# A change to a kernel

A Trainium2 kernel in Tile. Each change is traced through the code before it is run; then its result is given, and at the end why.

## The inputs

The reference program's inputs, by name, type and shape:

~~~text
x: float32 [16, 48, 48, 96]
L0_conv_in_proj_w: float32 [384, 96]
L0_conv_conv_w: float32 [3, 3, 1, 192]
L0_conv_conv_b: float32 [192]
L0_conv_x_proj_w: float32 [4, 38, 192]
L0_conv_dt_proj_w: float32 [4, 192, 6]
L0_conv_dt_proj_b: float32 [4, 192]
L0_conv_A_log: float32 [4, 192, 16]
L0_conv_Ds: float32 [4, 192]
L0_conv_out_proj_w: float32 [96, 192]
L0_conv_e1_w: float32 [384, 192]
L0_conv_e1_b: float32 [384]
L0_conv_bn1_g: float32 [384]
L0_conv_bn1_b: float32 [384]
L0_conv_bn1_m: float32 [384]
L0_conv_bn1_v: float32 [384]
L0_conv_e2_w: float32 [3, 3, 1, 384]
L0_conv_e2_b: float32 [384]
L0_conv_bn2_g: float32 [384]
L0_conv_bn2_b: float32 [384]
L0_conv_bn2_m: float32 [384]
L0_conv_bn2_v: float32 [384]
L0_conv_e3_w: float32 [96, 384]
L0_conv_e3_b: float32 [96]
L0_conv_se1_w: float32 [48, 96]
L0_conv_se1_b: float32 [48]
L0_conv_se2_w: float32 [96, 48]
L0_conv_se2_b: float32 [96]
L0_ffn_W1: float32 [384, 96]
L0_ffn_b1: float32 [384]
L0_ffn_W2: float32 [96, 384]
L0_ffn_b2: float32 [96]
L1_conv_in_proj_w: float32 [384, 96]
L1_conv_conv_w: float32 [192, 1, 3, 3]
L1_conv_conv_b: float32 [192]
L1_conv_x_proj_w: float32 [4, 38, 192]
L1_conv_dt_proj_w: float32 [4, 192, 6]
L1_conv_dt_proj_b: float32 [4, 192]
L1_conv_A_logs: float32 [768, 16]
L1_conv_Ds: float32 [768]
L1_conv_out_norm_g: float32 [192]
L1_conv_out_norm_b: float32 [192]
L1_conv_out_proj_w: float32 [96, 192]
L1_ffn_W1: float32 [384, 96]
L1_ffn_b1: float32 [384]
L1_ffn_W2: float32 [96, 384]
L1_ffn_b2: float32 [96]
~~~

## The kernel

This version passes the check below.

~~~python
import collections
import inspect
import itertools
from contextlib import ExitStack
import numpy as np
import concourse.bass as bass
import concourse.tile as tile
from concourse import mybir
from concourse._compat import with_exitstack
from concourse.masks import make_identity
F32 = mybir.dt.float32
F16 = mybir.dt.float16
F8 = mybir.dt.float8e5
AF = mybir.ActivationFunctionType
ALU = mybir.AluOpType
AX = mybir.AxisListType
NB = 16
HW = 48
L = HW * HW
DM = 96
DI = 192
NS = 16
DR = 6
NT = L // 128
HID = 384
PW = HW + 2
SUB = 384
CH = 2 * SUB
NCH = L // CH
ND = 32
NG = 4
GROUPS = NS // NG
STEPS = 2 * NCH * 12 * GROUPS
SPARE = 1.0
_P = np.arange(128)
KK = np.stack([np.zeros(128, int), (_P >= 64).astype(int), np.ones(128, int)])
DD = np.stack([_P, 128 + _P % 64, _P])
DB = 128 + _P % 64
class Pack:
    def __init__(self):
        self.at, self.n, self.parts = {}, 0, []
    def add(self, name, a):
        a = np.asarray(a)
        a = a.reshape(a.shape[0], -1)
        self.at[name] = (self.n, a.shape[1], a.shape[0])
        self.n += a.shape[1]
        self.parts.append(a)
    def array(self):
        out = np.zeros((128, self.n), np.float32)
        for (at, width, rows), a in zip(self.at.values(), self.parts):
            out[:rows, at : at + width] = a
        return out
def pack_scan(pk, t, in_proj_w, conv_w, conv_b, x_proj_w, dt_proj_w, dt_proj_b, a_log, ds, out_w):
    wt = in_proj_w.T
    pk.add(t + "wxa", wt[:, :128])
    pk.add(t + "wxb", wt[:, DB])
    pk.add(t + "wza", wt[:, DI : DI + 128])
    pk.add(t + "wzb", wt[:, DI + 128 :])
    pairs = np.zeros((128, 6), np.float32)
    pairs[:64, :3], pairs[64:, :3], pairs[:64, 3:] = conv_w[128:, 0::3], conv_w[128:, 1::3], conv_w[128:, 2::3]
    pk.add(t + "cw", np.concatenate([conv_w[:128], pairs], 1))
    pk.add(t + "cb", np.stack([conv_b[:128], conv_b[DB]], 1))
    wbc = np.zeros((128, 3, 4, NS, 2), np.float32)
    wdt = np.zeros((128, 3, 4, DR), np.float32)
    dtw = np.zeros((4, DR, 2, 3, 128), np.float32)
    vec = np.zeros((128, 2, 3), np.float32)
    dsv = np.zeros((128, 2, 3), np.float32)
    al = np.zeros((ND, NG, 2, 3, 4, GROUPS), np.float32)
    for pair in range(2):
        for j in range(3):
            k = 2 * pair + KK[j]
            rows = x_proj_w[k, :, DD[j]]
            for kk in range(2):
                on = KK[j] == kk
                wdt[on, j, 2 * pair + kk] = rows[on, :DR]
                wbc[on, j, 2 * pair + kk, :, 0] = rows[on, DR : DR + NS]
                wbc[on, j, 2 * pair + kk, :, 1] = rows[on, DR + NS :]
                dtw[2 * pair + kk, :, pair, j, on] = dt_proj_w[k, DD[j]][on]
            vec[:, pair, j] = dt_proj_b[k, DD[j]]
            dsv[:, pair, j] = ds[k, DD[j]]
            rates = a_log[k, DD[j]].reshape(4, ND, GROUPS, NG)
            al[:, :, pair, j] = rates.transpose(1, 3, 0, 2)
    pk.add(t + "wbc", wbc)
    pk.add(t + "wdt", wdt)
    pk.add(t + "dtw", dtw.reshape(4 * DR, -1))
    pk.add(t + "dtb", vec)
    pk.add(t + "ds", dsv)
    pk.add(t + "al", al.reshape(128, -1))
    pk.add(t + "owa", out_w.T[:128])
    pk.add(t + "owb", out_w.T[128:])
def cols(v, n=3):
    return np.asarray(v).reshape(n, 128).T
def folds():
    return np.repeat(np.eye(ND, dtype=np.float32), NG, 0)
def sub(ap):
    return ap.rearrange("p (q f) -> p q f", f=SUB)
def img(ap, w=HW):
    return ap.rearrange("p (h w) -> p h w", w=w)
def swapped(ap):
    return ap.rearrange("p (w h) -> p h w", h=HW)
NQ = L // SUB
PQ = SUB // HW
TQ = SUB // 128
class Net:
    def __init__(self, ctx, tc, wpack, at, b2, ffw):
        self.tc, self.nc = tc, tc.nc
        nc = self.nc
        pool = lambda name, **kw: ctx.enter_context(tc.tile_pool(name=name, **kw))
        self.const = pool("const", bufs=1)
        self.dram = pool("dram", bufs=1, space=bass.MemoryType.DRAM)
        self.small = pool("small", bufs=2)
        self.sw = pool("sw", bufs=2)
        self.ps = pool("ps", bufs=2, space=bass.MemoryType.PSUM)
        self.psy = pool("psy", bufs=1, space=bass.MemoryType.PSUM)
        self.big = pool("big", bufs=6)
        self.one = pool("one", bufs=1)
        self.work = pool("work", bufs=2)
        self.pq = pool("pq", bufs=2, space=bass.MemoryType.PSUM)
        self.w = self.const.tile([128, wpack.shape[1]], F32, name="wpack_sb")
        self.at = at
        half = wpack.shape[1] // 2
        nc.sync.dma_start(self.w[:, :half], wpack[:, :half])
        nc.scalar.dma_start(self.w[:, half:], wpack[:, half:])
        self.ident = self.const.tile([128, 128], F32, name="ident")
        make_identity(nc, self.ident)
        self.ones = self.const.tile([128, 1], F32, name="ones")
        nc.vector.memset(self.ones, 1.0)
        self.centre = self.const.tile([128, 4, DI], F32, name="centre")
        nc.vector.memset(self.centre, -1.0 / DI)
        nc.vector.memset(self.centre[64:, 1, :], 0.0)
        nc.vector.memset(self.centre[:64, 2, :], 0.0)
        for k, n, at in ((0, slice(0, 128), 0), (1, slice(0, 64), 128), (2, slice(64, 128), 128), (3, slice(0, 128), 0)):
            c = self.centre[n, k, at : at + n.stop - n.start]
            nc.vector.tensor_tensor(c, c, self.ident[n, n], ALU.add)
        self.ident16 = self.const.tile([128, 128], F16, name="ident16")
        nc.vector.tensor_copy(self.ident16, self.ident)
        self.ones16 = self.const.tile([128, 128], F16, name="ones16")
        nc.vector.memset(self.ones16, 0.0)
        nc.vector.memset(self.ones16[:1, :], 1.0)
        self.eps = {}
        for e in (1e-6, 1e-5):
            self.eps[e] = self.const.tile([128, 1], F32, name=f"eps{len(self.eps)}")
            nc.vector.memset(self.eps[e], e)
        self.a, self.skip = {}, {}
        for t in ("l0", "l1"):
            a = self.const.tile([128, 2 * 12 * GROUPS], F32, name=t + "_a")
            nc.scalar.activation(a, self.get(t + "al"), AF.Exp)
            nc.vector.tensor_scalar_mul(a, a, -1.0)
            self.a[t] = a
            d = self.small.tile([128, 3], F32, name="dsum")
            dv = self.get(t + "ds")
            nc.vector.tensor_tensor(d, dv[:, 0:3], dv[:, 3:6], ALU.add)
            self.skip[t] = self.const.tile([128, 3, 128], F32, name=t + "_skip")
            for j in range(3):
                nc.vector.tensor_scalar_mul(self.skip[t][:, j, :], self.ident, d[:, j : j + 1])
        self.bn = {}
        for t, bias in (("bn1", "e1b"), ("bn2", "e2b")):
            s = self.const.tile([128, 3], F32, name=t + "_s")
            nc.scalar.activation(s, self.get(t + "v"), AF.Sqrt, bias=self.eps[1e-5])
            nc.vector.reciprocal(s, s)
            nc.vector.tensor_tensor(s, s, self.get(t + "g"), ALU.mult)
            b = self.const.tile([128, 3], F32, name=t + "_b")
            nc.vector.tensor_tensor(b, self.get(bias), self.get(t + "m"), ALU.subtract)
            nc.vector.tensor_tensor(b, b, s, ALU.mult)
            nc.vector.tensor_tensor(b, b, self.get(t + "b"), ALU.add)
            self.bn[t] = (s, b)
        self.ow1 = {}
        for v, name in (("g", "ong"), ("b", "onb")):
            for i, half in enumerate("ab"):
                n = (128, 64)[i]
                o = self.const.tile([n, DM], F32, name=f"ow{half}{v}")
                nc.vector.tensor_scalar_mul(o, self.get("l1ow" + half), self.get(name)[:n, i : i + 1])
                self.ow1[v, half] = o
        self.ff = {}
        for i, t in enumerate(("l0", "l1")):
            st = self.bigt([128, HID + 3 * DM], "st")
            nc.sync.dma_start(st, ffw[:, i])
            w8 = self.const.tile([128, HID + 3 * DM], F8, name=t + "_w8")
            nc.vector.tensor_copy(w8, st, saturate=False)
            b8 = self.small.tile([128, 3], F8, name="b8")
            nc.vector.tensor_copy(b8, self.get(t + "b1"), saturate=False)
            b1 = self.const.tile([128, 3], F32, name=t + "_b1")
            nc.vector.tensor_copy(b1, b8)
            b2s = self.bigt([128, DM], "b2s")
            nc.scalar.dma_start(b2s, b2[i : i + 1, :].broadcast_to([128, DM]))
            b28 = self.bigt([128, DM], "b28", F8)
            nc.vector.tensor_copy(b28, b2s, saturate=False)
            b2q = self.const.tile([128, TQ * DM], F16, name=t + "_b2")
            for k in range(TQ):
                nc.vector.tensor_copy(b2q[:, k * DM : (k + 1) * DM], b28)
            self.ff[t] = (w8, b1, b2q)
        self.taps = {}
        twice = self.bigt([128, 128], "twice")
        for i in range(2):
            nc.vector.tensor_tensor(
                twice[:, 64 * i : 64 * i + 64], self.ident[:, :64], self.ident[:, 64:], ALU.add
            )
        for name, w, at, of, n in (
            ("l0a", "l0cw", 0, self.ident, 9),
            ("l0b", "l0cw", 9, twice, 6),
            ("l1a", "l1cw", 0, self.ident, 9),
            ("l1b", "l1cw", 9, twice, 6),
            ("e0", "e2w", 0, self.ident, 9),
            ("e1", "e2w", 9, self.ident, 9),
            ("e2", "e2w", 18, self.ident, 9),
        ):
            dg = self.one.tile([128, 9, 128], F32, name="dg")
            nc.vector.memset(dg, 0.0)
            for k in range(n):
                nc.vector.tensor_scalar_mul(dg[:, k, :], of, self.get(w)[:, at + k : at + k + 1])
            d = self.dram.tile([128, 9 * 128], F32, name="taps_" + name)
            nc.sync.dma_start(d, dg.rearrange("p k m -> p (k m)"))
            self.taps[name] = d
        self.load = {"gp": 0.0, "ve": 0.0}
        self.s = []
        for i in range(2):
            d = lambda name, shape: self.dram.tile(shape, F32, name=f"{name}_{i}")
            self.s.append(
                {
                    "x": d("x", [128, NT * DM]),
                    "xt": d("xt", [DM, L]),
                    "u": [d(f"u{j}", [128, L]) for j in range(3)],
                    "y": [d(f"y{j}", [128, L]) for j in range(3)],
                    "bc": d("bc", [4 * NS, NCH * 2 * CH]),
                    "dd": {(p, j): d(f"dd{p}{j}", [128, NCH * 2 * CH]) for p in range(2) for j in range(3)},
                }
            )
    def get(self, name):
        at, width, rows = self.at[name]
        return self.w[:rows, at : at + width]
    def bigt(self, shape, name, dt=F32):
        return self.big.tile(shape, dt, name=name, tag="big")
    def pst(self, name="pst"):
        return self.pq.tile([128, 512], F32, name=name, tag="pq")
    def piped(self, n, weight, *stages, by=2):
        vals = [None] * n
        n2 = n // by
        assert n2 * by == n
        for t in range(n2 + len(stages) - 1):
            for k in reversed(range(len(stages))):
                for q in range(by * (t - k), by * (t - k + 1)) if 0 <= t - k < n2 else ():
                    vals[q] = stages[k](q, vals[q])
            yield weight
    def columns(self, weight, put, *terms, by=2):
        nc = self.nc
        def product(q, _):
            o = self.pst()
            for k, (w, y) in enumerate(terms):
                y = y(q) if callable(y) else img(y[:, q * SUB : (q + 1) * SUB])
                nc.tensor.matmul(
                    img(o[: w.shape[1], :SUB]), lhsT=w, rhs=y, start=(k == 0), stop=(k == len(terms) - 1)
                )
            return o
        yield from self.piped(NQ, weight, product, put, by=by)
    def gp(self, us):
        self.load["gp"] += us
    def ve(self, us):
        self.load["ve"] += us
    def norm(self, x, eps):
        nc = self.nc
        m = self.small.tile([128, NT], F32, name="m")
        nc.vector.tensor_reduce(m, x, AX.X, ALU.add)
        nc.vector.tensor_scalar_mul(m, m, -1.0 / DM)
        self.ve(2.4)
        yield 1
        xm = self.bigt([128, NT, DM], "xm")
        for i in range(NT):
            nc.scalar.activation(xm[:, i, :], x[:, i, :], AF.Identity, bias=m[:, i : i + 1])
            if i % 3 == 2:
                yield 0.8
        sq = self.bigt([128, NT, DM], "sq")
        for i in range(2):
            at = slice(i * NT // 2, (i + 1) * NT // 2)
            nc.scalar.activation(sq[:, at], xm[:, at], AF.Square)
            yield 0.8
        s = self.small.tile([128, NT], F32, name="s")
        nc.vector.tensor_reduce(s, sq, AX.X, ALU.add)
        self.ve(2)
        yield 1
        nc.scalar.activation(s, s, AF.Sqrt, bias=self.eps[eps], scale=1.0 / DM)
        yield 1.5
        r = self.small.tile([128, NT], F32, name="r")
        nc.vector.reciprocal(r, s)
        yield 1
        for i in range(NT):
            nc.scalar.activation(xm[:, i, :], xm[:, i, :], AF.Identity, scale=r[:, i : i + 1])
            if i % 3 == 2:
                yield 0.8
        return xm
    def channels_first(self, xn, dt, name):
        nc = self.nc
        xt = self.bigt([DM, L], name, dt)
        def turned(q, _):
            p = self.pst()
            for i in range(TQ):
                nc.tensor.transpose(p[:DM, i * 128 : (i + 1) * 128], xn[:, TQ * q + i, :], self.ident)
            return p
        def put(q, p):
            out = xt[:, q * SUB : (q + 1) * SUB]
            if dt == F32:
                nc.scalar.copy(out, p[:DM, :SUB])
            else:
                nc.scalar.activation(out, p[:DM, :SUB], AF.Identity, saturate=False)
        yield from self.piped(NQ, 0.9, turned, put)
        return xt
    def padded(self, name):
        nc = self.nc
        p = self.bigt([128, PW * PW], name)
        nc.gpsimd.memset(p[:, : PW + 1], 0.0)
        sides = p[:, PW - 2 : PW - 2 + PW * (PW - 1)].rearrange("p (r w) -> p r w", w=PW)
        nc.gpsimd.memset(sides[:, :, 0:3], 0.0)
        nc.gpsimd.memset(p[:, PW * (PW - 1) :], 0.0)
        return p
    def inside(self, p, q, x=1):
        return img(p, PW)[:, 1 + PQ * q : 1 + PQ + PQ * q, x : x + HW]
    def diagonals(self, name):
        dg = self.one.tile([128, 9, 128], F32, name="dg")
        self.nc.sync.dma_start(dg.rearrange("p k m -> p (k m)"), self.taps[name])
        return dg
    def conv(self, p, dg, put, half=False):
        nc = self.nc
        if half:
            taps = [(k, 0, 128) for k in range(3)] + [(k, 2, 64) for k in range(3)]
        else:
            taps = [(*divmod(k, 3), 128) for k in range(9)]
        last = None
        for q in range(NQ):
            o = self.pst()
            for k, (i, j, n) in enumerate(taps):
                nc.tensor.matmul(
                    img(o[:, :SUB]),
                    lhsT=dg[:n, k, :],
                    rhs=img(p[:n], PW)[:, PQ * q + i : PQ * q + i + PQ, j : j + HW],
                    start=(k == 0),
                    stop=(k == len(taps) - 1),
                )
                if k == 2 and last is not None:
                    put(q - 1, last)
                if k % 3 == 2:
                    yield 0.95
            last = o
        yield 0.5
        put(NQ - 1, last)
        yield 0.8
    def before(self, t, s, x):
        nc = self.nc
        xn = yield from self.norm(x, 1e-6)
        xt = yield from self.channels_first(xn, F32, "xt")
        nc.sync.dma_start(s["xt"], xt)
        u = [None] * 3
        cb = self.get(t + "cb")
        for name, half in (("wxa", "a"), ("wxb", "b")):
            dg = self.diagonals(t + half)
            p = self.padded(name)
            def pixels(q, o):
                if half == "a":
                    nc.scalar.copy(self.inside(p, q), img(o[:, :SUB]))
                else:
                    nc.scalar.copy(self.inside(p[:64], q), img(o[:64, :SUB]))
                    nc.scalar.copy(self.inside(p[64:], q, 0), img(o[64:, :SUB]))
            yield from self.columns(0.9 if half == "a" else 1.2, pixels, (self.get(t + name), xt))
            if half == "a":
                u[0] = self.bigt([128, L], "u0")
                def put(q, o):
                    nc.scalar.activation(
                        u[0][:, q * SUB : (q + 1) * SUB], o[:, :SUB], AF.Identity, bias=cb[:, 0:1]
                    )
                yield from self.conv(p, dg, put)
                nc.scalar.activation(u[0], u[0], AF.Silu)
                yield 2
                nc.sync.dma_start(s["u"][0], u[0])
                u[2] = self.bigt([128, L], "u2")
                for i in range(3):
                    at = slice(i * HW // 3, (i + 1) * HW // 3)
                    nc.scalar.copy(swapped(u[2])[:, at], img(u[0])[:, at])
                    yield 1
                nc.sync.dma_start(s["u"][2], u[2])
            else:
                u[1] = self.bigt([128, L], "u1")
                def put(q, o):
                    nc.scalar.activation(
                        u[1][:64, q * SUB : (q + 1) * SUB], o[:64, :SUB], AF.Identity, bias=cb[:64, 1:2]
                    )
                    nc.scalar.activation(
                        swapped(u[1][64:])[:, PQ * q : PQ * q + PQ, :],
                        img(o[64:, :SUB]),
                        AF.Identity,
                        bias=cb[64:, 1:2],
                    )
                yield from self.conv(p, dg, put, True)
                nc.scalar.activation(u[1], u[1], AF.Silu)
                yield 2
                nc.sync.dma_start(s["u"][1], u[1])
        wbc = self.get(t + "wbc").rearrange("p (j m) -> p j m", j=3)
        wdt = self.get(t + "wdt").rearrange("p (j m) -> p j m", j=3)
        dts = self.bigt([4 * DR, L], "dts")
        def put(q, o):
            nc.scalar.copy(dts[:, q * SUB : (q + 1) * SUB], o[: 4 * DR, :SUB])
        yield from self.columns(1, put, *((wdt[:, j, :], u[j]) for j in range(3)), by=1)
        rows = {}
        def put(q, o):
            c, half = divmod(q, 2)
            if half == 0:
                rows[c] = self.work.tile([128, CH], F32, name="row", tag="w3")
            nc.scalar.copy(rows[c][:, half * SUB : (half + 1) * SUB], o[:, :SUB])
            if half == 1:
                to = s["bc"].rearrange("r (c w f) -> r c w f", c=NCH, w=2)[:, c]
                nc.sync.dma_start(to, rows[c])
        yield from self.columns(1, put, *((wbc[:, j, :], u[j]) for j in range(3)), by=1)
        dtw = self.get(t + "dtw").rearrange("p (a m) -> p a m", m=128)
        def inputs(pair, j, dl):
            to = s["dd"][pair, j].rearrange("p (c w f) -> p c w f", c=NCH, w=2)
            for c in range(NCH):
                du = self.work.tile([128, CH], F32, name="du", tag="w3")
                cs = slice(c * CH, (c + 1) * CH)
                nc.gpsimd.tensor_tensor(du, dl[:, cs], u[j][:, cs], ALU.mult)
                self.gp(1.82)
                if c == 0:
                    nc.sync.dma_start(to[:, :, 0, :], dl.rearrange("p (c f) -> p c f", c=NCH))
                nc.sync.dma_start(to[:, c, 1, :], du)
                yield
        beside = iter(())
        for pair in range(2):
            for j in range(3):
                col = 3 * pair + j
                dl = self.bigt([128, L], "dl")
                def put(q, o):
                    nc.scalar.activation(
                        dl[:, q * SUB : (q + 1) * SUB],
                        o[:, :SUB],
                        AF.Identity,
                        bias=self.get(t + "dtb")[:, col : col + 1],
                    )
                for w in self.columns(1, put, (dtw[:, col, :], dts)):
                    next(beside, None)
                    yield w
                nc.scalar.activation(dl, dl, AF.Softplus)
                yield 2
                beside = inputs(pair, j, dl)
        for _ in beside:
            yield 1.3
    def scans(self, phases):
        nc, tc = self.nc, self.tc
        steps = []
        for f, (t, s, _, _) in enumerate(phases):
            for pair in range(2):
                for c in range(NCH) if pair == 0 else reversed(range(NCH)):
                    for j in range(3):
                        for i in range(0, 4, 2):
                            for g in range(GROUPS):
                                steps += [(f, t, s, pair, c, j, i + k, g) for k in range(2)]
        rates = {t: a.rearrange("p (a b i g) -> p a b i g", a=2, b=3, i=4) for t, a in self.a.items()}
        todo = [work for _, _, work, _ in phases]
        total = [w for _, _, _, w in phases]
        given = [0.0] * len(phases)
        ds, bcs, firsts, cur, pys, hcs = {}, {}, {}, {}, {}, {}
        folds, done = collections.deque(), []
        kept = {"carry": None, "before": None, "here": True}
        def ready(f):
            assert f == 0 or todo[f - 1] is None, "what a scan reads is not written yet"
        def load_d(tile):
            f, t, s, pair, c, j, i, g = steps[tile // 2 * 2 * GROUPS + tile % 2]
            ready(f)
            d = self.sw.tile([128, 2, CH], F32, name="d", bufs=4)
            rows = s["dd"][pair, j][32 * i : 32 * i + 32, c * 2 * CH : (c + 1) * 2 * CH]
            nc.sync.dma_start(d.rearrange("p w f -> p (w f)"), rows.unsqueeze(1).broadcast_to([ND, NG, 2 * CH]))
            ds[tile] = d
        def load_bc(block, g):
            f, t, s, pair, c, j, i, _ = steps[block * 6 * GROUPS]
            ready(f)
            b = self.sw.tile([128, 2, CH], F32, name="bc", bufs=6)
            at = (2 * pair + KK[j][32 * i]) * NS + g * NG
            rows = s["bc"][at : at + NG, c * 2 * CH : (c + 1) * 2 * CH]
            nc.sync.dma_start(b.rearrange("p w f -> p (w f)"), rows.unsqueeze(0).broadcast_to([ND, NG, 2 * CH]))
            bcs[block, g] = b
        def load_first(group):
            f, t, s, pair, c, j, i, g = steps[group * 4 * GROUPS]
            ready(f)
            firsts[group] = self.sw.tile([128, CH], F32, name="first", bufs=1)
            nc.sync.dma_start(firsts[group], s["u" if pair == 0 else "y"][j][:, c * CH : (c + 1) * CH])
        def of(n):
            return ds[n // (2 * GROUPS) * 2 + n % 2], bcs[n // (6 * GROUPS), n // 2 % GROUPS]
        def decays(n):
            f, t, s, pair, c, j, i, g = steps[n]
            a = self.ps.tile([128, 2, 512], F32, name="a", tag="ps").rearrange("p q f -> p (q f)")[:, :CH]
            nc.scalar.activation(a, of(n)[0][:, 0, :], AF.Exp, scale=rates[t][:, pair, j, i, g : g + 1])
            cur["a", n] = a
        def added(n):
            d, bc = of(n)
            b = self.sw.tile([128, CH], F32, name="b", bufs=4)
            nc.gpsimd.tensor_tensor(b, d[:, 1, :], bc[:, 0, :], ALU.mult)
            cur["b", n] = b
        def folded(n, hcs):
            f, t, s, pair, c, j, i, g = steps[n]
            group = n // (4 * GROUPS)
            if (i, g) == (0, 0):
                py = self.psy.tile([128, 2, 512], F32, name="py")
                pys[group] = py
                first = firsts.pop(group)
                for q in range(2):
                    nc.tensor.matmul(
                        py[:, q, :SUB],
                        lhsT=self.skip[t][:, j, :] if pair == 0 else self.ident,
                        rhs=first[:, q * SUB : (q + 1) * SUB],
                        start=True,
                        stop=False,
                    )
                if (group + 1) * 4 * GROUPS % STEPS:
                    load_first(group + 1)
            py = pys[group]
            for q in range(2):
                for k in range(2):
                    nc.tensor.matmul(
                        py[32 * (i + k) : 32 * (i + k) + 32, q, :SUB],
                        lhsT=self.fold,
                        rhs=hcs[k][:, q * SUB : (q + 1) * SUB],
                        start=False,
                        stop=(g == GROUPS - 1),
                    )
            if (i, g) == (2, GROUPS - 1):
                done.append(group)
        def stored(group):
            f, t, s, pair, c, j, i, g = steps[group * 4 * GROUPS]
            yt = self.sw.tile([128, CH], F32, name="yt", bufs=1)
            nc.scalar.copy(sub(yt), pys.pop(group)[:, :, :SUB])
            nc.sync.dma_start(s["y"][j][:, c * CH : (c + 1) * CH], yt)
        def step(n):
            f, t, s, pair, c, j, i, g = steps[n]
            if (j, i, g) == (0, 0, 0):
                kept["before"] = kept["carry"] if c != (0, NCH - 1)[pair] else None
                kept["carry"] = self.sw.tile([128, 12 * GROUPS], F32, name="carry")
            way = (lambda ap: ap) if pair == 0 else (lambda ap: ap[:, ::-1])
            last = CH - 1 if pair == 0 else 0
            at = (4 * j + i) * GROUPS + g
            start = 0.0 if kept["before"] is None else kept["before"][:, at : at + 1]
            a, b, cc = cur.pop(("a", n)), cur.pop(("b", n)), of(n)[1][:, 1, :]
            load = self.load
            load["gp"] = max(load["gp"], load["ve"] - 4.0)
            here = load["gp"] + 2 * 1.82 > load["ve"] + 1.81 + SPARE
            load["gp"] += 1.82 if here else 2 * 1.82
            load["ve"] += 2.76 if here else 1.81
            h = a if here else self.sw.tile([128, CH], F32, name="h")
            nc.vector.tensor_tensor_scan(way(h), way(a), way(b), start, ALU.mult, ALU.add)
            hc = self.sw.tile([128, CH], F32, name="hc", bufs=6)
            def product():
                (nc.vector if here else nc.gpsimd).tensor_tensor(hc, h, cc, ALU.mult)
            if here:
                product()
                product = None
            if c != (NCH - 1, 0)[pair]:
                nc.scalar.copy(kept["carry"][:, at : at + 1], h[:, last : last + 1])
            hcs[n] = hc
            if n % 2:
                folds.append((n + (3 if not here else 1 if kept["here"] else 2), n - 1))
            kept["here"] = here
            return product
        blocks, tiles = len(steps) // (6 * GROUPS), len(steps) // GROUPS
        bc_at = collections.defaultdict(list)
        for block in range(blocks):
            for g, slot in enumerate((-16, -16, -6, -4)):
                at = block * 6 * GROUPS
                bc_at[at + (slot if at % STEPS else max(slot, -10))].append((block, g))
        for n in range(-4 * GROUPS - 2, len(steps) + 4):
            for block, g in bc_at.get(n, ()):
                load_bc(block, g)
            if (n + 8) % STEPS == 0 and n + 8 < len(steps):
                load_first((n + 8) // (4 * GROUPS))
            if (n + 2) % (2 * GROUPS) == 0:
                tile = (n + 2) // GROUPS + 2
                for k in range(tile, tile + 2):
                    if 0 <= k < tiles:
                        load_d(k)
            if 0 <= n < len(steps):
                f = n // STEPS
                share = (n % STEPS + 1 - START) / (END - START)
                here = 0
                while todo[f] is not None and (share >= 1 or given[f] < total[f] * share - (here > 0)):
                    w = next(todo[f], None)
                    if w is None:
                        todo[f] = None
                    else:
                        given[f] += w
                        here += w
            product = step(n) if 0 <= n < len(steps) else None
            if 0 <= n + 2 < len(steps):
                decays(n + 2)
            if 0 <= n + 3 < len(steps):
                added(n + 3)
            if product:
                product()
            while folds and folds[0][0] <= n:
                _, m = folds.popleft()
                folded(m, (hcs.pop(m), hcs.pop(m + 1)))
            if done:
                stored(done.pop())
    def loaded_y(self, s):
        y = []
        for j in range(3):
            y.append(self.bigt([128, L], f"y{j}"))
            self.nc.sync.dma_start(y[j], s["y"][j])
        same = lambda yj: lambda q: img(yj[:, q * SUB : (q + 1) * SUB])
        turned = lambda yj: lambda q: swapped(yj)[:, q * PQ : (q + 1) * PQ]
        return y, same(y[0]), same(y[1]), turned(y[1]), turned(y[2])
    def merge(self, s):
        nc = self.nc
        y, y0, y1, y1t, y2t = self.loaded_y(s)
        yield 2
        def put(q, o):
            nc.scalar.copy(y[0][:, q * SUB : (q + 1) * SUB], o[:, :SUB])
        yield from self.columns(1.2, put, (self.ident, y0), (self.ident, y2t))
        def put(q, o):
            nc.scalar.copy(y[1][:64, q * SUB : (q + 1) * SUB], o[:64, :SUB])
        yield from self.columns(1.2, put, (self.ident[:, :64], y1), (self.ident[:, 64:], y1t))
        return y[0], y[1][:64]
    def gate(self, t, s, ya, yb):
        nc = self.nc
        xt = self.bigt([DM, L], "xt")
        nc.sync.dma_start(xt, s["xt"])
        yield 1
        z = []
        for name, n in (("wza", 128), ("wzb", 64)):
            zi = self.bigt([n, L], name)
            z.append(zi)
            def put(q, o):
                nc.scalar.copy(zi[:, q * SUB : (q + 1) * SUB], o[:n, :SUB])
            yield from self.columns(0.9, put, (self.get(t + name), xt))
        for zi in z:
            nc.scalar.activation(zi, zi, AF.Silu)
        yield 3
        for c in range(NCH):
            for zi, y in zip(z, (ya, yb)):
                cs = slice(c * CH, (c + 1) * CH)
                nc.gpsimd.tensor_tensor(y[:, cs], y[:, cs], zi[:, cs], ALU.mult)
                self.gp(1.82)
                yield 1
        return z
    def branch(self, ya, yb):
        nc = self.nc
        s1, b1 = self.bn["bn1"]
        s2, b2 = self.bn["bn2"]
        t2 = self.bigt([DM, L], "t2")
        for m in range(3):
            dg = self.diagonals(f"e{m}")
            p = self.padded("e1")
            def pixels(q, o):
                nc.scalar.activation(
                    self.inside(p, q), img(o[:, :SUB]), AF.Relu, bias=b1[:, m : m + 1], scale=s1[:, m : m + 1]
                )
            ms = slice(m * 128, (m + 1) * 128)
            yield from self.columns(1.2, pixels, (self.get("e1a")[:, ms], ya), (self.get("e1c")[:, ms], yb))
            full = self.bigt([128, L], "tm")
            def put(q, o):
                nc.scalar.activation(
                    full[:, q * SUB : (q + 1) * SUB],
                    o[:, :SUB],
                    AF.Relu,
                    bias=b2[:, m : m + 1],
                    scale=s2[:, m : m + 1],
                )
            yield from self.conv(p, dg, put)
            def put(q, o):
                cs = slice(q * SUB, (q + 1) * SUB)
                if m == 0:
                    nc.scalar.activation(t2[:, cs], o[:DM, :SUB], AF.Identity, bias=self.get("e3b"))
                else:
                    nc.scalar.copy(t2[:, cs], o[:DM, :SUB])
            terms = [(self.get("e3w")[:, m * DM : (m + 1) * DM], full)]
            if m > 0:
                terms.append((self.ident[:DM, :DM], t2))
            yield from self.columns(0.9 if m == 0 else 1.2, put, *terms)
        mean = self.small.tile([DM, 1], F32, name="mean")
        nc.vector.tensor_reduce(mean, t2, AX.X, ALU.add)
        nc.vector.tensor_scalar_mul(mean, mean, 1.0 / L)
        self.ve(2.7)
        yield 1.5
        o = self.pst()
        nc.tensor.matmul(o[:48, :1], lhsT=self.get("se1w"), rhs=mean, start=True, stop=True)
        yield 1
        s48 = self.small.tile([48, 1], F32, name="s48")
        nc.scalar.activation(s48, o[:48, :1], AF.Relu, bias=self.get("se1b"))
        yield 1
        o = self.pst()
        nc.tensor.matmul(o[:DM, :1], lhsT=self.get("se2w"), rhs=s48, start=True, stop=True)
        yield 1
        s96 = self.small.tile([DM, 1], F32, name="s96")
        nc.scalar.activation(s96, o[:DM, :1], AF.Sigmoid, bias=self.get("se2b"))
        yield 1.5
        dg = self.small.tile([DM, DM], F32, name="dg96", bufs=1)
        nc.vector.tensor_scalar_mul(dg, self.ident[:DM, :DM], s96)
        yield 1
        return t2, dg
    def products(self, o, q, terms, start):
        for i in range(TQ):
            at = (TQ * q + i) * 128
            for k, (y, w) in enumerate(terms):
                self.nc.tensor.matmul(
                    o[:, i * DM : (i + 1) * DM],
                    lhsT=y[:, at : at + 128],
                    rhs=w,
                    start=start and k == 0,
                    stop=k == len(terms) - 1 and (start or i == TQ - 1),
                )
    def rows(self, x, q):
        return x[:, TQ * q : TQ * (q + 1), :].rearrange("p s c -> p (s c)")
    def add_out(self, x, terms, scaled=(), scale=None):
        nc = self.nc
        def first(q, _):
            o = self.pst()
            self.products(o, q, scaled, True)
            return o
        def times(q, o):
            y = self.work.tile([128, TQ * DM], F32, name="y2", tag="w3")
            for i in range(TQ):
                at, cs = TQ * q + i, slice(i * DM, (i + 1) * DM)
                nc.scalar.activation(y[:, cs], o[:, cs], AF.Identity, scale=scale[:, at : at + 1])
            return y
        def second(q, y):
            o = self.pst()
            for k, yk in enumerate([self.rows(x, q)] + ([] if y is None else [y])):
                nc.tensor.matmul(o[:, : TQ * DM], lhsT=self.ident, rhs=yk, start=k == 0, stop=False)
            self.products(o, q, terms, False)
            return o
        def put(q, o):
            nc.scalar.copy(self.rows(x, q), o[:, : TQ * DM])
        yield from self.piped(NQ, 1.2, *([first, times] if scaled else []), second, put, by=1)
    def centred(self, s):
        nc = self.nc
        y, *parts = self.loaded_y(s)
        sqa, sqb = (self.bigt([n, L], "sq") for n in (128, 64))
        yield 2
        def put(n, into, sq):
            def put(q, o):
                cs = slice(q * SUB, (q + 1) * SUB)
                nc.scalar.activation(sq[:, cs], o[:n, :SUB], AF.Square)
                nc.scalar.copy(into[:n, cs], o[:n, :SUB])
            return put
        halves = [
            self.columns(1.2, put(n, into, sq), *((self.centre[:, k, at : at + n], p) for k, p in enumerate(parts)), by=1)
            for n, into, sq, at in ((128, y[0], sqa, 0), (64, y[1], sqb, 128))
        ]
        for a, b in zip(*halves):
            yield a + b
        ya, yb = y[0], y[1][:64]
        o = self.pst()
        for i in range(NT):
            for k, sq in enumerate((sqa, sqb)):
                nc.tensor.matmul(
                    o[:, i : i + 1],
                    lhsT=sq[:, i * 128 : (i + 1) * 128],
                    rhs=self.ones[: sq.shape[0], :],
                    start=(k == 0),
                    stop=(k == 1),
                )
            if i % 3 == 2:
                yield 0.8
        yield 0.5
        r = self.small.tile([128, NT], F32, name="rt")
        nc.scalar.activation(r, o[:, :NT], AF.Sqrt, bias=self.eps[1e-5], scale=1.0 / DI)
        yield 1.5
        nc.vector.reciprocal(r, r)
        return ya, yb, r
    def feed_forward(self, t, x):
        nc = self.nc
        w8, b1, b2 = self.ff[t]
        xn = yield from self.norm(x, 1e-5)
        xq = yield from self.channels_first(xn, F8, "xq")
        hq = self.bigt([128, 3, L], "hq", F8)
        h1 = {}
        def hidden(n, _):
            q, m = divmod(n, 3)
            o = self.pst()
            nc.tensor.matmul(
                o[:, :SUB],
                lhsT=w8[:DM, m * 128 : (m + 1) * 128],
                rhs=xq[:, q * SUB : (q + 1) * SUB],
                start=True,
                stop=True,
            )
            return o
        def rounded(n, o):
            q, m = divmod(n, 3)
            if m == 0:
                h1[q] = self.work.tile([128, 3, SUB], F16, name="h1", tag="w3")
            nc.scalar.copy(h1[q][:, m, :], o[:, :SUB])
            nc.scalar.activation(h1[q][:, m, :], h1[q][:, m, :], AF.Relu, bias=b1[:, m : m + 1])
        def packed(n, _):
            q, m = divmod(n, 3)
            if m == 2:
                nc.vector.tensor_copy(hq[:, :, q * SUB : (q + 1) * SUB], h1[q], saturate=False)
                self.ve(1)
        yield from self.piped(3 * NQ, 0.8, hidden, rounded, packed, by=1)
        def product(q, _):
            o = self.pst()
            for i in range(TQ):
                at = (TQ * q + i) * 128
                for m in range(3):
                    nc.tensor.matmul(
                        o[:, i * DM : (i + 1) * DM],
                        lhsT=hq[:, m, at : at + 128],
                        rhs=w8[:, HID + m * DM : HID + (m + 1) * DM],
                        start=(m == 0),
                        stop=(m == 2),
                    )
            return o
        y1 = self.bigt([128, NT, DM], "y1", F16)
        def half(q, o):
            nc.scalar.copy(self.rows(y1, q), o[:, : TQ * DM])
        yield from self.piped(NQ, 1, product, half)
        def biased(q, _):
            o = self.pst()
            nc.tensor.matmul(o[:, : TQ * DM], lhsT=self.ident16, rhs=self.rows(y1, q), start=True, stop=False)
            nc.tensor.matmul(o[:, : TQ * DM], lhsT=self.ones16, rhs=b2, start=False, stop=True)
            return o
        yield from self.piped(NQ, 0.9, biased, half)
        def added(q, _):
            o = self.pst()
            nc.tensor.matmul(o[:, : TQ * DM], lhsT=self.ident, rhs=self.rows(x, q), start=True, stop=False)
            nc.tensor.matmul(o[:, : TQ * DM], lhsT=self.ident16, rhs=self.rows(y1, q), start=False, stop=True)
            return o
        def put(q, o):
            nc.scalar.copy(self.rows(x, q), o[:, : TQ * DM])
        yield from self.piped(NQ, 0.9, added, put)
    def tokens(self, src):
        x = self.bigt([128, NT, DM], "xs")
        self.nc.sync.dma_start(x, src)
        return x
    def first(self, i, src):
        x = self.tokens(src)
        yield 4
        yield from self.before("l0", self.s[i], x)
    def middle(self, i, src):
        nc, s = self.nc, self.s[i]
        ya, yb = yield from self.merge(s)
        yield from self.gate("l0", s, ya, yb)
        t2, dg = yield from self.branch(ya, yb)
        x = self.tokens(src)
        yield 4
        yield from self.add_out(x, [(ya, self.get("l0owa")), (yb, self.get("l0owb")), (t2, dg)])
        yield from self.feed_forward("l0", x)
        nc.sync.dma_start(s["x"], x.rearrange("p s c -> p (s c)"))
        yield from self.before("l1", s, x)
    def final(self, i, out):
        nc, s = self.nc, self.s[i]
        ya, yb, r = yield from self.centred(s)
        za, zb = yield from self.gate("l1", s, ya, yb)
        x = self.tokens(s["x"].rearrange("p (s c) -> p s c", c=DM))
        yield 4
        yield from self.add_out(
            x,
            [(za, self.ow1["b", "a"]), (zb, self.ow1["b", "b"])],
            [(ya, self.ow1["g", "a"]), (yb, self.ow1["g", "b"])],
            r,
        )
        yield from self.feed_forward("l1", x)
        nc.sync.dma_start(out, x)
WORK = {"first": 123.7, "middle": 297.2, "final": 104.1}
START, END = 4, 276
@with_exitstack
def metaformer_kernel(ctx: ExitStack, tc: tile.TileContext, x, wpack, at, b2, ffw, fold, out):
    nc = tc.nc
    net = Net(ctx, tc, wpack, at, b2, ffw)
    net.fold = net.const.tile([128, ND], F32, name="fold_sb")
    nc.scalar.dma_start(net.fold, fold)
    image = lambda ap, m: ap[m].rearrange("(s p) c -> p s c", p=128)
    first = lambda m: (net.first(m % 2, image(x, m)), WORK["first"])
    middle = lambda m: (net.middle(m % 2, image(x, m)), WORK["middle"])
    final = lambda m: (net.final(m % 2, image(out, m)), WORK["final"])
    phases = []
    def phase(t, m, *work):
        gens = [g for g, _ in work]
        phases.append((t, net.s[m % 2], itertools.chain(*gens), sum(w for _, w in work)))
    for m in range(0, NB, 2):
        phase("l0", m, *([final(m - 1)] if m else []), first(m + 1))
        phase("l0", m + 1, middle(m))
        phase("l1", m, middle(m + 1))
        phase("l1", m + 1, final(m), *([first(m + 2)] if m + 2 < NB else []))
    with tc.manual_schedule():
        for _ in first(0)[0]:
            pass
        net.scans(phases)
        for _ in final(NB - 1)[0]:
            pass
def packed(i):
    pk = Pack()
    for t, cw, al, ds in (
        ("l0", i["L0_conv_conv_w"].reshape(9, DI).T, "A_log", "Ds"),
        ("l1", i["L1_conv_conv_w"].reshape(DI, 9), "A_logs", "Ds"),
    ):
        g = lambda n: i[f"L{t[1]}_conv_{n}"]
        pack_scan(
            pk,
            t,
            g("in_proj_w"),
            cw,
            g("conv_b"),
            g("x_proj_w"),
            g("dt_proj_w"),
            g("dt_proj_b"),
            g(al).reshape(4, DI, NS),
            g(ds).reshape(4, DI),
            g("out_proj_w"),
        )
        pk.add(t + "b1", cols(i[f"L{t[1]}_ffn_b1"]))
    g = lambda n: i[f"L0_conv_{n}"]
    for t in ("bn1", "bn2"):
        for v in "gbmv":
            pk.add(t + v, cols(g(f"{t}_{v}")))
    pk.add("e1b", cols(g("e1_b")))
    pk.add("e2b", cols(g("e2_b")))
    pk.add("e1a", g("e1_w").T[:128])
    pk.add("e1c", g("e1_w").T[128:])
    pk.add("e2w", g("e2_w").reshape(9, 3, 128).transpose(2, 1, 0))
    pk.add("e3w", g("e3_w").T.reshape(3, 128, DM).transpose(1, 0, 2))
    pk.add("e3b", g("e3_b")[:, None])
    pk.add("se1w", g("se1_w").T)
    pk.add("se1b", g("se1_b")[:, None])
    pk.add("se2w", g("se2_w").T)
    pk.add("se2b", g("se2_b")[:, None])
    for n in ("g", "b"):
        v = i[f"L1_conv_out_norm_{n}"]
        pk.add("on" + n, np.stack([v[:128], np.concatenate([v[128:], np.zeros(64, np.float32)])], 1))
    ffw = np.zeros((128, 2, HID + 3 * DM), np.float32)
    for k in range(2):
        ffw[:DM, k, :HID] = i[f"L{k}_ffn_W1"].T
        ffw[:, k, HID:] = i[f"L{k}_ffn_W2"].T.reshape(3, 128, DM).transpose(1, 0, 2).reshape(128, 3 * DM)
    b2 = np.stack([i["L0_ffn_b2"], i["L1_ffn_b2"]])
    return pk, ffw, b2
def kernel(**inputs):
    import concourse.bacc as bacc
    from concourse.bass_utils import run_bass_kernel_spmd
    i = {k: np.asarray(v) for k, v in inputs.items()}
    pk, ffw, b2 = packed(i)
    x = np.ascontiguousarray(i["x"]).reshape(NB, L, DM)
    arrays = {
        "in_x_dram": x,
        "in_wpack_dram": pk.array(),
        "in_b2_dram": b2,
        "in_ffw_dram": ffw,
        "in_fold_dram": folds(),
    }
    nc = bacc.Bacc("TRN2", target_bir_lowering=False, num_devices=1)
    ap = {
        n: nc.dram_tensor(n, a.shape, mybir.dt.from_np(a.dtype), kind="ExternalInput").ap()
        for n, a in arrays.items()
    }
    out = nc.dram_tensor("out_0_dram", (NB, L, DM), F32, kind="ExternalOutput").ap()
    with tile.TileContext(nc) as tc:
        metaformer_kernel(
            tc,
            ap["in_x_dram"],
            ap["in_wpack_dram"],
            pk.at,
            ap["in_b2_dram"],
            ap["in_ffw_dram"],
            ap["in_fold_dram"],
            out,
        )
    r = run_bass_kernel_spmd(nc, [arrays], core_ids=[0])
    return r.results[0]["out_0_dram"].reshape(NB, HW, HW, DM)
~~~

## The check

Each version is built for the chip and then run in the instruction-level simulator with its race detector on. The run must end, and the outputs must be finite and agree with the reference within bounds. A version can fail by a data race, a semaphore race, a deadlock, NaN or inf, wrong values, a read of memory that it has not written, or a refusal by the build. The simulator fills memory that was never written with NaN and refuses most reads of bytes that still belong to an earlier tile. Tile gives a tile its slot at its first write; tiles of one tag take their slots in the order in which the code first writes them, while other ready work may be reordered; a deadlock over slots is found when the kernel is built.

## Change 1, to the kernel above

~~~diff
--- before.py
+++ after.py
@@ -315,7 +315,7 @@
         return img(p, PW)[:, 1 + PQ * q : 1 + PQ + PQ * q, x : x + HW]
     def diagonals(self, name):
         dg = self.one.tile([128, 9, 128], F32, name="dg")
-        self.nc.sync.dma_start(dg.rearrange("p k m -> p (k m)"), self.taps[name])
+        self.nc.scalar.dma_start(dg.rearrange("p k m -> p (k m)"), self.taps[name])
         return dg
     def conv(self, p, dg, put, half=False):
         nc = self.nc
@@ -334,14 +334,14 @@
                     start=(k == 0),
                     stop=(k == len(taps) - 1),
                 )
-                if k == 2 and last is not None:
+                if k == 5 and last is not None:
                     put(q - 1, last)
                 if k % 3 == 2:
-                    yield 0.95
+                    yield 1
             last = o
-        yield 0.5
+        yield 1
         put(NQ - 1, last)
-        yield 0.8
+        yield 0.6
     def before(self, t, s, x):
         nc = self.nc
         xn = yield from self.norm(x, 1e-6)
@@ -578,9 +578,12 @@
                     w = next(todo[f], None)
                     if w is None:
                         todo[f] = None
+                        print("phase", f, "given", given[f], "of", total[f], "at", n % STEPS)
                     else:
                         given[f] += w
                         here += w
+            if done:
+                stored(done.pop())
             product = step(n) if 0 <= n < len(steps) else None
             if 0 <= n + 2 < len(steps):
                 decays(n + 2)
@@ -591,32 +594,29 @@
             while folds and folds[0][0] <= n:
                 _, m = folds.popleft()
                 folded(m, (hcs.pop(m), hcs.pop(m + 1)))
-            if done:
-                stored(done.pop())
     def loaded_y(self, s):
         y = []
         for j in range(3):
             y.append(self.bigt([128, L], f"y{j}"))
-            self.nc.sync.dma_start(y[j], s["y"][j])
+            self.nc.scalar.dma_start(y[j], s["y"][j])
         same = lambda yj: lambda q: img(yj[:, q * SUB : (q + 1) * SUB])
         turned = lambda yj: lambda q: swapped(yj)[:, q * PQ : (q + 1) * PQ]
-        return y, same(y[0]), same(y[1]), turned(y[1]), turned(y[2])
+        xt = self.bigt([DM, L], "xt")
+        self.nc.scalar.dma_start(xt, s["xt"])
+        return xt, y, same(y[0]), same(y[1]), turned(y[1]), turned(y[2])
     def merge(self, s):
         nc = self.nc
-        y, y0, y1, y1t, y2t = self.loaded_y(s)
+        xt, y, y0, y1, y1t, y2t = self.loaded_y(s)
         yield 2
         def put(q, o):
             nc.scalar.copy(y[0][:, q * SUB : (q + 1) * SUB], o[:, :SUB])
-        yield from self.columns(1.2, put, (self.ident, y0), (self.ident, y2t))
+        yield from self.columns(0.85, put, (self.ident, y0), (self.ident, y2t), by=1)
         def put(q, o):
             nc.scalar.copy(y[1][:64, q * SUB : (q + 1) * SUB], o[:64, :SUB])
-        yield from self.columns(1.2, put, (self.ident[:, :64], y1), (self.ident[:, 64:], y1t))
-        return y[0], y[1][:64]
-    def gate(self, t, s, ya, yb):
-        nc = self.nc
-        xt = self.bigt([DM, L], "xt")
-        nc.sync.dma_start(xt, s["xt"])
-        yield 1
+        yield from self.columns(0.85, put, (self.ident[:, :64], y1), (self.ident[:, 64:], y1t), by=1)
+        return xt, y[0], y[1][:64]
+    def gate(self, t, xt, ya, yb):
+        nc = self.nc
         z = []
         for name, n in (("wza", 128), ("wzb", 64)):
             zi = self.bigt([n, L], name)
@@ -632,9 +632,9 @@
                 cs = slice(c * CH, (c + 1) * CH)
                 nc.gpsimd.tensor_tensor(y[:, cs], y[:, cs], zi[:, cs], ALU.mult)
                 self.gp(1.82)
-                yield 1
+                yield 0.8
         return z
-    def branch(self, ya, yb):
+    def branch(self, ya, yb, src):
         nc = self.nc
         s1, b1 = self.bn["bn1"]
         s2, b2 = self.bn["bn2"]
@@ -647,7 +647,7 @@
                     self.inside(p, q), img(o[:, :SUB]), AF.Relu, bias=b1[:, m : m + 1], scale=s1[:, m : m + 1]
                 )
             ms = slice(m * 128, (m + 1) * 128)
-            yield from self.columns(1.2, pixels, (self.get("e1a")[:, ms], ya), (self.get("e1c")[:, ms], yb))
+            yield from self.columns(1.4, pixels, (self.get("e1a")[:, ms], ya), (self.get("e1c")[:, ms], yb))
             full = self.bigt([128, L], "tm")
             def put(q, o):
                 nc.scalar.activation(
@@ -667,7 +667,9 @@
             terms = [(self.get("e3w")[:, m * DM : (m + 1) * DM], full)]
             if m > 0:
                 terms.append((self.ident[:DM, :DM], t2))
-            yield from self.columns(0.9 if m == 0 else 1.2, put, *terms)
+            yield from self.columns(0.9 if m == 0 else 1.4, put, *terms)
+            if m == 1:
+                x = self.tokens(src)
         mean = self.small.tile([DM, 1], F32, name="mean")
         nc.vector.tensor_reduce(mean, t2, AX.X, ALU.add)
         nc.vector.tensor_scalar_mul(mean, mean, 1.0 / L)
@@ -688,7 +690,7 @@
         dg = self.small.tile([DM, DM], F32, name="dg96", bufs=1)
         nc.vector.tensor_scalar_mul(dg, self.ident[:DM, :DM], s96)
         yield 1
-        return t2, dg
+        return t2, dg, x
     def products(self, o, q, terms, start):
         for i in range(TQ):
             at = (TQ * q + i) * 128
@@ -722,10 +724,10 @@
             return o
         def put(q, o):
             nc.scalar.copy(self.rows(x, q), o[:, : TQ * DM])
-        yield from self.piped(NQ, 1.2, *([first, times] if scaled else []), second, put, by=1)
+        yield from self.piped(NQ, 1.7 if scaled else 1.2, *([first, times] if scaled else []), second, put, by=1)
     def centred(self, s):
         nc = self.nc
-        y, *parts = self.loaded_y(s)
+        xt, y, *parts = self.loaded_y(s)
         sqa, sqb = (self.bigt([n, L], "sq") for n in (128, 64))
         yield 2
         def put(n, into, sq):
@@ -735,11 +737,11 @@
                 nc.scalar.copy(into[:n, cs], o[:n, :SUB])
             return put
         halves = [
-            self.columns(1.2, put(n, into, sq), *((self.centre[:, k, at : at + n], p) for k, p in enumerate(parts)), by=1)
+            self.columns(1.7, put(n, into, sq), *((self.centre[:, k, at : at + n], p) for k, p in enumerate(parts)), by=1)
             for n, into, sq, at in ((128, y[0], sqa, 0), (64, y[1], sqb, 128))
         ]
-        for a, b in zip(*halves):
-            yield a + b
+        for weights in zip(*halves):
+            yield from weights
         ya, yb = y[0], y[1][:64]
         o = self.pst()
         for i in range(NT):
@@ -758,7 +760,7 @@
         nc.scalar.activation(r, o[:, :NT], AF.Sqrt, bias=self.eps[1e-5], scale=1.0 / DI)
         yield 1.5
         nc.vector.reciprocal(r, r)
-        return ya, yb, r
+        return xt, ya, yb, r
     def feed_forward(self, t, x):
         nc = self.nc
         w8, b1, b2 = self.ff[t]
@@ -822,29 +824,26 @@
         yield from self.piped(NQ, 0.9, added, put)
     def tokens(self, src):
         x = self.bigt([128, NT, DM], "xs")
-        self.nc.sync.dma_start(x, src)
+        self.nc.scalar.dma_start(x, src)
         return x
     def first(self, i, src):
         x = self.tokens(src)
-        yield 4
+        yield 3
         yield from self.before("l0", self.s[i], x)
     def middle(self, i, src):
         nc, s = self.nc, self.s[i]
-        ya, yb = yield from self.merge(s)
-        yield from self.gate("l0", s, ya, yb)
-        t2, dg = yield from self.branch(ya, yb)
-        x = self.tokens(src)
-        yield 4
+        xt, ya, yb = yield from self.merge(s)
+        yield from self.gate("l0", xt, ya, yb)
+        t2, dg, x = yield from self.branch(ya, yb, src)
         yield from self.add_out(x, [(ya, self.get("l0owa")), (yb, self.get("l0owb")), (t2, dg)])
         yield from self.feed_forward("l0", x)
         nc.sync.dma_start(s["x"], x.rearrange("p s c -> p (s c)"))
         yield from self.before("l1", s, x)
     def final(self, i, out):
         nc, s = self.nc, self.s[i]
-        ya, yb, r = yield from self.centred(s)
-        za, zb = yield from self.gate("l1", s, ya, yb)
+        xt, ya, yb, r = yield from self.centred(s)
         x = self.tokens(s["x"].rearrange("p (s c) -> p s c", c=DM))
-        yield 4
+        za, zb = yield from self.gate("l1", xt, ya, yb)
         yield from self.add_out(
             x,
             [(za, self.ow1["b", "a"]), (zb, self.ow1["b", "b"])],
~~~

### Trace

1. The hunks in diff order.
- `diagonals`: the DMA into `dg` (pool `one`, 1 slot) moves from the SP queue to the ACT queue.
- `conv`: the evacuation of `last` moves from k==2 to k==5 (tag `pq`, 2 slots); weights change.
- `scans`: a print is added. `stored` moves from the end of an iteration to the middle of the next, after the side work (`psy`, 1 slot; `yt`; DRAM `y`).
- `loaded_y`: ACT-queue DMAs, and `xt` is loaded there (tag `big`, 6 slots). `merge` uses by=1 and returns `xt`.
- `gate` takes `xt`. `branch` takes `src` and loads `x` after m==1.
- `add_out` and `centred` change weights; the zip now yields two numbers.
- `tokens`: ACT queue. `first` changes a weight; `middle` and `final`: new tuples, and `final` loads `x` before `gate`.

2. Names. `merge` returns three values and `middle` unpacks three. `centred` returns four and `final` unpacks four. `branch` returns `t2, dg, x`. `gate("l0", xt, ya, yb)` matches its signature. `yield from weights` iterates a tuple of two floats. Each half gives 6+1=7 ticks, so both last puts run. Closed.

3. Do the `big` slots suffice? In `middle`, y0, y1, y2 and xt make 4. y2 ends with the first `columns`, and za, zb make 5. In `branch` after m==1: y0, y1, t2, x; in m==2 p and full make 6. In `final`: y0, y1, y2, xt, sqa, sqb make 6. Then y2, sqa and sqb end, and y0, y1, xt, x, za, zb make 6. None needs a seventh, and each release belongs to work already written. `xt` is `[DM, L]`, no larger than the tag's other tiles.

4. `conv` and `pq`. At q, `o` takes the second slot beside `last`. `put(q - 1, last)` comes at k==5, before the next `o`. With `half` there are 6 taps, so k==5 is the last tap and the put precedes `last = o`. The closing put takes the last tile. Two slots are enough.

5. Does the side work read `y` before `stored` writes it? The last pair of a phase is step 287, due no later than 290, position 2 of the next phase. `stored` now runs at position 3. Work needs share > 0, so position 4 is the first trip with `loaded_y`. The write is traced first and Tile tracks the DRAM tile. At the very end the fold comes at len+2 at the latest and `stored` at len+3, the last trip of `range(..., len(steps) + 4)`. For pair 1, group 9 reads what group 6 stored by step 115, while `load_first(9)` comes after step 128. Group 11 reads what group 8 stored by 147, and is loaded after 160. Closed.

6. Can the single `py` slot close a cycle? Step 16k-1 not `here` gives a fold due at 16k+2; 16k and 16k+1 both `here` give the next group's first fold at 16k+2 too. Then PE meets the new `py` matmul while the old copy is not yet traced. Before the change that copy followed with no side work between. Now side work of iteration 16k+3 stands before it on ACT. A cycle needs an ACT op there that waits for a PE op of the same iteration, since that PE op stands behind the blocked matmul. `piped` runs put before product in a tick, so a single tick waits only for PE work of an earlier iteration. The danger is two ticks in iteration 16k+3.

7. Ticks in `middle`: budget per step 297.2/272 = 1.0926, a second tick when the given sum stays over 1 below the target. Running the weights:
- position 19: target 17.48, after one tick 16.6, single;
- 35: 35.1, single; 51: target 52.45, given 51.7, single;
- 67, 99: within 0.2 in `conv`; 83: no tick;
- 115: 122.9, single; 131: target 139.86, given 138.9, single; 147: target 157.34, given 156.4, single; 163: single;
- 179: target 192.306, given 191.3, double, but both ticks scale `xm` on ACT with no PE op;
- 195: target 209.79, given 208.7, double in `conv`;
- 211, 227, 243, 259: single.
At 195 a tick of `conv` has a put. The tile put there was finished by the tick at 194, traced before the folds of 194. No cycle.

8. Position 275 drains everything, and 275 = 16*17+3. The `middle` sum is 298.2, and at 274 at least 295.6 is given; what remains is `beside`, GpSimd multiplies and SP DMAs. `final` plus `first` sums to 229.4 against 227.8, and the tail is again `beside`. `first` alone sums to 122.4 under 123.7. Budgets there are below 0.84 a step, so doubles do not build up.

9. The last phase is `final` alone: the sum is 107.0 against 104.1. At 274 the target is 103.72 and 104.3 has been given, so 275 runs three ticks of the last `piped`: put(0,1), product(2,3), put(2,3), and so on. There put(2,3) on ACT waits for PE work of iteration 275. If steps 271, 272, 273 of that phase are not-here, here, here, the `py` matmul of group 17 stands before product(2,3), and the copy that frees it stands behind put(2,3) on ACT. That is a cycle if both engines keep written order. The pattern arises at roughly one boundary in three; `load` over 9216 steps decides it, and the printed lines do not allow that sum by hand. Whether `manual_schedule` fixes written order on each engine is left out too. It stays possible, not shown.

10. ACT-queue DMAs. A DMA waits on its issuing sequencer, so a wait holds ACT. `diagonals` waits for the prior `conv` matmuls, in earlier ticks. `loaded_y` waits for the `yt` DMA, whose ACT copy is already ahead. `tokens` at m==1 waits for slots freed by earlier work. The final read of `s["x"]` follows a write a whole phase earlier. The Trainium skill's DMA page says ordering comes from the completion semaphore, not the queue; Tile emits those waits for tracked tiles. No cycle and no race.

11. Values. The same products and sums are formed; `x` is loaded from the same source and not written before `add_out`. DRAM `xt` is read before `before("l1")` rewrites it. No value changes.

12. Weighing. The only open fault is the possible slot cycle at position 275 of the last phase, needing one pattern of `here` and fixed engine order. Everything else closes. The riskiest new access is the delayed `stored` against `loaded_y`, closed by the start at position 4 after `stored` at position 3 at the latest. The forecast is a pass, with deadlock as the alternative.

Verdict before the run: it passes the check (chance of passing: 77 in 100).

### Result

The version deadlocked.

~~~text
DeadlockException: Deadlock detected!
Tile py_139767 (needed by I-139768, InstMatmult from kernel.py::501) is waiting for a slot of tag 'py' (without tag= or offset=, a tile's tag is its name) of pool 'psy' (bufs=1); all of that tag's slots are held by py_139577.
Tile first_139770 (needed by I-139771, InstDMACopy from kernel.py::480) is waiting for a slot of tag 'first' (without tag= or offset=, a tile's tag is its name) of pool 'sw' (bufs=1); all of that tag's slots are held by first_139580.
If the tiles on a line above must be live at the same time, raise bufs= for their tag or give some of them another tag.
  line 946, in kernel: with tile.TileContext(nc) as tc:
~~~

## Trying a fix

The new `py` matmul on PE waits for the old `py`; the load of `first` waits for a matmul queued behind it. That load follows only a group other than 17, so step 9's position 275 is not this place. When step 16k-1 is not `here` and the next two are, both folds fall in iteration 16k+2, and the moved `stored` lies behind side work in 16k+3. In `centred` one tick writes product_a(q), then put_b(q-1). The product reads `turned(y[1])`, strided over all columns and 128 partitions; the put overwrites `y[1][:64]` there, so ACT waits for PE. By the weights, the last phase likely does this at position 35. A repair must trace the copy before side work whenever two groups are open. Reordering `centred` would leave the drain at 275 exposed.

~~~diff
--- before.py
+++ after.py
@@ -595,4 +595,6 @@
                 _, m = folds.popleft()
                 folded(m, (hcs.pop(m), hcs.pop(m + 1)))
+            if len(pys) > 1:
+                stored(done.pop())
     def loaded_y(self, s):
         y = []
~~~

Two entries in `pys` mean that the next group was opened before the last one was copied; `done` then holds exactly that last group. Its copy is now traced in the same iteration, ahead of any side tick, so no ACT wait on later PE work precedes it. Otherwise the delayed copy still precedes the next `py` matmul. Space and values stay as they were. A fault of the ACT-queue loads, hidden until now, is the remaining risk; a pass is likely. Chance of passing: 90 in 100.

The patched version passed the check.

The run confirms that the build's deadlock is gone and the results hold; it was not run on a chip. It does not show that `centred` at position 35 was the failing tick. The patch cures the fault and gives up the delayed `stored` only where two groups are open. In the first try "A repair must trace the copy before side work" is too strong: the new `py` matmul could be kept behind the copy.

## Why change 1 failed

The copy that frees a one-slot PSUM tag may have no ACT work before it that needs PE work written after the tag's next matmul, if that matmul was written first. A write to SBUF counts: it waits for each earlier matmul that reads those bytes. The rule comes from each engine keeping its written order and from a slot being given at the first write.

Before the change `stored` directly followed the fold loop, so no side work came between, though the new `py` could be written first there too.

On a chip. The build stops while the instructions are being ordered, so no program exists and nothing reaches a chip.

The trace in hindsight. Step 6 went wrong. It had the double fold and the late copy, but closed single ticks with "a single tick waits only for PE work of an earlier iteration", having considered only the PSUM tile a put reads. The SBUF write was not checked.

For `final` alone, with 104.1/272 a step and weights 2, then 1.7 and 1.7 per pair, position 35 = 16*2+3 has target 12.25 over 12.2 given, so the tick with product(3) and put(2) runs exactly there. That this was the failing place is likely, not shown.

Step 9 had the fold pattern and an ACT op waiting for PE work of its own iteration, but placed them at group 17. Its "roughly one boundary in three" had no support. Step 12 then weighed the cycle too low.

The sums in steps 8 and 9 are also false: each is short by 2.4 for every `norm` in it. The weights add up to 303.0 for `middle`, 124.8 for `first` (over 123.7, not under), 234.2 for `final` plus `first`, and 109.4 for `final` alone. So in the last phase 104.0 has been given at 274 and six ticks run at 275, not three. In the phases with `middle` and with `final` plus `first`, a put tick and the `Softplus` on ACT still remain at 275, not only `beside`; in the very first phase, `first` alone, only `beside` remains. In step 7 the doubles at 179 and 195 are false for the same reason: 192.1 and 209.1 have been given there, so each is a single tick. Other figures of step 7 are off too: the sums after the tick at 35, 51 and 115 are 35.5, 51.5 and 122.8; at 67 and 99 they are 0.4 over and 0.8 under the target, not within 0.2; and at 83 a tick does run, since 87.1 is below the target of 87.41. All of these are still single ticks. None of these errors hides the cycle at position 35. The patched version writes the copy at 16k+2 whenever two groups are open, so the ticks at 275 cannot come before it either.

To carry over. When the copy that frees a one-slot PSUM tag is moved behind other traced work, check whether the tag's next tile can be written first, and then check every ACT op in between for any wait on PE, including in-place writes over operands that a matmul of the same tick still reads.
